# A change to a kernel

A Trainium2 kernel in raw Bass. Each change is traced through the code before it is run; then its result is given, and at the end why.

## The inputs

From the reference program:

~~~python
kernel_name = 'mk_vit_tower_d4_tok_img1024_r4_225faa'
~~~

The reference program's inputs, by name, type and shape:

~~~text
x: float32 [32, 3, 96, 96]
L0_tok_weight: float32 [256, 768]
L0_tok_class_token: float32 [1, 1, 256]
L0_tok_pos_embedding: float32 [1, 1, 256]
L0_attn_Wq: float32 [256, 256]
L0_attn_Wk: float32 [256, 256]
L0_attn_Wv: float32 [256, 256]
L0_attn_u: float32 [16, 16]
L0_attn_v: float32 [16, 16]
L0_attn_Wo: float32 [256, 256]
L0_attn_bo: float32 [256]
L0_ffn_w1: float32 [1024, 256]
L0_ffn_conv_w: float32 [1024, 1, 3]
L0_ffn_conv_b: float32 [1024]
L0_ffn_w2: float32 [256, 1024]
L1_attn_W1: float32 [256, 256]
L1_attn_b1: float32 [256]
L1_attn_W2: float32 [16, 256]
L1_attn_b2: float32 [16]
L1_attn_W3: float32 [16, 256]
L1_attn_b3: float32 [16]
L1_attn_A: float32 [256, 16]
L1_ffn_W1: float32 [4, 256, 1024]
L1_ffn_b1: float32 [4, 1024]
L1_ffn_W2: float32 [4, 1024, 256]
L1_ffn_b2: float32 [4, 256]
L1_ffn_Wu: float32 [256, 1]
L1_ffn_bu: float32 [1]
L2_attn_W_in: float32 [256, 1024]
L2_attn_conv_w: float32 [4, 1, 512]
L2_attn_conv_b: float32 [512]
L2_attn_W_x: float32 [512, 96]
L2_attn_W_dt: float32 [64, 512]
L2_attn_b_dt: float32 [512]
L2_attn_A_log: float32 [512, 16]
L2_attn_D: float32 [512]
L2_attn_W_out: float32 [512, 256]
L2_ffn_router_w: float32 [256, 16]
L2_ffn_gate_w: float32 [16, 256, 256]
L2_ffn_up_w: float32 [16, 256, 256]
L2_ffn_down_w: float32 [16, 256, 256]
L3_attn_w_ln1: float32 [256]
L3_attn_w_ln2: float32 [256]
L3_attn_W_qkvz: float32 [256, 3072]
L3_attn_W_ba: float32 [256, 16]
L3_attn_conv_w: float32 [2048, 4]
L3_attn_dt_bias: float32 [8]
L3_attn_A_log: float32 [8]
L3_attn_gate_norm_w: float32 [128]
L3_attn_W_out: float32 [1024, 256]
L3_attn_W_router: float32 [256, 8]
L3_attn_W_gate_e: float32 [8, 256, 128]
L3_attn_W_up_e: float32 [8, 256, 128]
L3_attn_W_down_e: float32 [8, 128, 256]
L3_ffn_w_ln1: float32 [256]
L3_ffn_Wq: float32 [256, 1024]
L3_ffn_Wkva: float32 [256, 64]
L3_ffn_Wkvb: float32 [32, 512]
L3_ffn_Wo: float32 [1024, 256]
L3_ffn_w_ln2: float32 [256]
L3_ffn_Wgate: float32 [256, 8]
L3_ffn_expert_bias: float32 [8]
L3_ffn_Wg: float32 [8, 256, 128]
L3_ffn_Wu: float32 [8, 256, 128]
L3_ffn_Wd: float32 [8, 128, 256]
L3_ffn_sWg: float32 [1, 256, 128]
L3_ffn_sWu: float32 [1, 256, 128]
L3_ffn_sWd: float32 [1, 128, 256]
~~~

## The kernel

This version passes the check below. Parts that the changes do not touch are left out, as marked.

~~~python
import math
from contextlib import ExitStack
import concourse.bass as bass
import numpy as np
from concourse import mybir
ALU = mybir.AluOpType
ACT = mybir.ActivationFunctionType
F32 = mybir.dt.float32
F32R = mybir.dt.float32r
BF16 = mybir.dt.bfloat16
U32 = mybir.dt.uint32
X = mybir.AxisListType.X
P = 128
B, S, D = 32, 37, 256
G = 3
TT = G * S
# ... lines 17 to 20 left out
CH = T // NCH
BANK = 512
# ... lines 23 to 39 left out
    def sb(name, shape, dt=F32):
        return stack.enter_context(nc.sbuf_tensor(name, shape, dt))
# ... lines 42 to 46 left out
    def link(ins):
        n[0] += 1
        ins.then_inc(sem, 1)
        eng.wait_ge(sem, at + n[0] + 1)
    link.count = lambda: n[0]
# ... lines 52 to 59 left out
        sb, ps = bufs(nc, stack)
# ... lines 61 to 172 left out
        sb, ps = bufs(nc, stack)
# ... lines 174 to 264 left out
                last.then_inc(s["tok_mm"], 1)
            turn(0)
            pe.wait_ge(s["tok_wq_ready"], 2)
            for i in range(1, NT):
                turn(i)
                product(i - 1)
            product(NT - 1)
        @block.vector
        def _(dve):
            link = chain(dve, s["tok_v"])
            nc.vector.memset(half[:, :], -0.5)
            nc.vector.tensor_copy(identb[:, :], ident[:, :])
            nc.vector.memset(ones[:, :], 1.0).then_inc(s["tok_half"], 1)
            dve.wait_ge(s["tok_wtot"], 2)
            link(nc.vector.tensor_scalar(wmean[:, :], pw[:, 0:1], 1.0 / (D * DIN), 1e-5, ALU.mult, ALU.max))
            link(nc.vector.reciprocal(wscale[:, :], wmean[:, :]))
            wf = w[:, :, :]
            link(nc.vector.tensor_scalar(wf, wf, wscale[:, 0:1], None, ALU.mult))
            link(nc.vector.tensor_scalar(wf, wf, ROUND, -ROUND, ALU.add, ALU.add))
            nc.vector.tensor_scalar(wq[:, :, :], wf, 1.0, -1.0, ALU.min, ALU.max).then_inc(s["tok_wq_ready"], 1)
            def largest(g):
                a, b = parts[g]
                dve.wait_ge(s[f"tok_x{g}"], 33)
                link(nc.vector.tensor_reduce(mx[:, a:b], x[:, a:b, :], X, ALU.max, apply_absolute_value=True))
                dve.wait_ge(s["tok_ss"], b + 1)
                nc.vector.tensor_scalar(ms[:, a:b], ss[:, a:b], 1.0 / DIN, 1e-6, ALU.mult, ALU.add
                                        ).then_inc(s["tok_ms"], 1)
            def scales(g):
                a, b = parts[g]
                dve.wait_ge(s["tok_r"], g + 2)
                link(nc.vector.tensor_tensor(mx[:, a:b], mx[:, a:b], r[:, a:b], ALU.mult))
                link(nc.vector.tensor_scalar(mx[:, a:b], mx[:, a:b], 1e-5, None, ALU.max))
                link(nc.vector.reciprocal(sc[:, a:b], mx[:, a:b]))
                link(nc.vector.tensor_scalar(sc[:, a:b], sc[:, a:b], 127.0, None, ALU.mult))
                link(nc.vector.tensor_scalar(inv[:, a:b], mx[:, a:b], 1.0 / 127.0, wmean[0:TT, 0:1], ALU.mult,
                                             ALU.mult))
            def scaled(i):
                one = x[:, i, :]
                nc.vector.tensor_scalar(one, one, r[:, i:i + 1], sc[:, i:i + 1], ALU.mult, ALU.mult
                                        ).then_inc(s["tok_scaled"], 1)
            def rounded(i):
                one = x[:, i, :]
                dve.wait_ge(s["tok_scaled"], i + 2)
                nc.vector.tensor_scalar(one, one, ROUND, -ROUND, ALU.add, ALU.add).then_inc(s["tok_rounded"], 1)
            def clipped(i):
                dve.wait_ge(s["tok_rounded"], i + 2)
                nc.vector.tensor_scalar(qb[:, i, :], x[:, i, :], 127.0, -128.0, ALU.min, ALU.max
                                        ).then_inc(s["tok_q_ready"], 1)
            def add(i):
                dve.wait_ge(s["tok_mm"], i + 2)
                dve.wait_ge(s["tok_base"], i + 2)
                nc.vector.scalar_tensor_tensor(h[:, i, :], po[i % 2][0:TT, 0:D], inv[:, i:i + 1], h[:, i, :], ALU.mult,
                                               ALU.add).then_inc(s["tok_hdone"], 1)
            LAG = 3
            largest(0)
            for g, (a, b) in enumerate(parts):
                scales(g)
                scaled(a)
                for i in range(a, b):
                    rounded(i)
                    if i + 1 < b:
                        scaled(i + 1)
                    clipped(i)
                    if i == a + 1 and g + 1 < len(parts):
                        largest(g + 1)
                    if i >= LAG:
                        add(i - LAG)
            for i in range(NT - LAG, NT):
                add(i)
def stage_attn0(nc, d, h, xT, ident):
    H, HG = 16, 8
    QG = 4
    NB = H // QG
    W = QG * S
    PG = (H + G - 1) // G
    with ExitStack() as stack:
        sb, ps = bufs(nc, stack)
        wq, wk, wv = (sb(f"a_w{n}", [P, KC, D]) for n in "qkv")
        wo = sb("a_wo", [G * 16, PG, D])
        bo = sb("a_bo", [TT, D])
# ... lines 345 to 350 stand in the diff
        band = sb("a_band", [TT, 2, S])
        norm_transpose(nc, "an", h, xT, ident, 1e-5, True, loads=[(x[:, :, :], d[f"a_{n}"]) for n, x in (
            ("wq", wq), ("wk", wk), ("wv", wv), ("wo", wo), ("tab", tab), ("texp", texp), ("band", band), ("uv", uv))]
            + [(x[:, :], d[f"a_{n}"]) for n, x in (("bo", bo), ("perm", perm), ("hmask", hmask), ("vmask", vmask))])
        s = sems(nc, stack, "a_zero a_qk_mm a_qk_done a_sw_mm a_sw_done a_qpad "
                            "a_qu_tile a_xrep a_kexp a_rot a_scores a_v_mm a_vexp a_probs a_max a_exp "
                            "a_turned a_summed a_pT a_pv a_oT a_out_mm a_hdone a_v1 a_v2")
        qu = sb("a_qu", [P, KC, T])
        qv = sb("a_qv", [P, KC, T + 1])
        sw = sb("a_sw", [P, KC, T + 1])
        kT = sb("a_kT", [P, KC, T])
        qum = sb("a_qum", [P, KC, G * TT])
        kexp = sb("a_kexp", [P, KC, G, HG, S])
        xrep = sb("a_xrep", [P, KC, G, G, S])
        r = [sb(f"a_r{n}", [P, KC, TT]) for n in (1, 2)]
        rt = [sb(f"a_rt{n}", [P, KC, TT]) for n in (1, 2)]
        m1 = sb("a_m1", [TT, NB, QG, S])
        m2 = sb("a_m2", [TT, NB, QG, S])
        e = sb("a_e", [TT, NB * QG, S])
        mx = sb("a_mx", [TT, H])
        sm = sb("a_sm", [TT, H])
        pT = sb("a_pTb", [TT, PG, TT])
        vexp = sb("a_vexpb", [TT, G, D])
        oT = sb("a_oTb", [G * 16, PG, TT])
        tmp = sb("a_tmp", [TT, D])
        psS = ps("a_psS", [P, NB, BANK])
        psT = ps("a_psT", [P, 2, BANK])
        psV = ps("a_psV", [P, 2, BANK])
        block = stack.enter_context(nc.Block())
        @block.tensor
        def _(pe):
            n = 0
            for w in (wq, wk):
                for c in range(KC):
                    for t in range(NCH):
                        if n >= 4:
                            pe.wait_ge(s["a_qk_done"], n - 2)
                        for k in range(KC):
                            last = nc.tensor.matmul(psS[:, n % 4, 0:CH], w[:, k, c * P:(c + 1) * P],
                                                    xT[:, k, t * CH:(t + 1) * CH], start=(k == 0), stop=(k == KC - 1))
                        last.then_inc(s["a_qk_mm"], 1)
                        n += 1
            pe.wait_ge(s["a_qk_done"], n + 1)
            for m in range(KC * NCH):
                if m >= 4:
                    pe.wait_ge(s["a_sw_done"], m - 2)
                c, t = divmod(m, NCH)
                nc.tensor.matmul(psS[:, m % 4, 0:CH], perm[:, :], qv[:, c, t * CH:(t + 1) * CH],
                                 start=True, stop=True).then_inc(s["a_sw_mm"], 1)
            pe.wait_ge(s["a_sw_done"], KC * NCH + 1)
            def scores(i):
                pe.wait_ge(s["a_qu_tile"], i + 2)
                pe.wait_ge(s["a_kexp"], i + 2)
                pe.wait_ge(s["a_rot"], i + 2)
                pe.wait_ge(s["a_summed"], i + 1)
                for g in range(NB):
                    c, o = divmod(g, 2)
                    for q in range(G):
                        nc.tensor.matmul(psS[0:TT, g, 0:W], qum[:, c, q * TT:(q + 1) * TT],
                                         kexp[:, c, q, o * QG:(o + 1) * QG, :].rearrange("p h j -> p (h j)"),
                                         start=(q == 0), stop=(q == G - 1))
                    for m in range(2):
                        last = nc.tensor.matmul(psS[0:TT, g, (m + 1) * W:(m + 2) * W], r[m][:, c, :],
                                                flat2(texp[:, o * QG:(o + 1) * QG, :]), start=True, stop=True)
                last.then_inc(s["a_scores"], 1)
            def values(i):
                pe.wait_ge(s["a_xrep"], i + 2)
                pe.wait_ge(s["a_vexp"], i + 1)
                for q in range(G):
                    for k in range(KC):
                        last = nc.tensor.matmul(psV[0:TT, q // 2, (q % 2) * D:(q % 2 + 1) * D],
                                                xrep[:, k, q, :, :].rearrange("p a j -> p (a j)"), wv[:, k, :],
                                                start=(k == 0), stop=(k == KC - 1))
                last.then_inc(s["a_v_mm"], 1)
            def turn(i):
                pe.wait_ge(s["a_probs"], i + 2)
                pe.wait_ge(s["a_hdone"], i + 1)
                for g in range(PG):
                    n = min(G, H - G * g) * S
                    last = nc.tensor.transpose(psT[0:n, g // 4, (g % 4) * TT:(g % 4 + 1) * TT],
                                               e[:, G * g:G * g + n // S, :].rearrange("p h j -> p (h j)"),
                                               ident[0:TT, 0:TT])
                last.then_inc(s["a_turned"], 1)
            def mix_values(i):
                pe.wait_ge(s["a_pT"], i + 2)
                pe.wait_ge(s["a_vexp"], i + 2)
                for g in range(PG):
                    m = min(G, H - G * g)
                    for q in range(G):
                        last = nc.tensor.matmul(psT[0:m * 16, g // 4, (g % 4) * TT + q * S:(g % 4) * TT + (q + 1) * S],
                                                vexp[0:m * S, q, g * 48:g * 48 + m * 16],
                                                pT[0:m * S, g, q * S:(q + 1) * S], start=True, stop=True)
                last.then_inc(s["a_pv"], 1)
            def project(i):
                pe.wait_ge(s["a_oT"], i + 2)
                for g in range(PG):
                    m = min(G, H - G * g) * 16
                    last = nc.tensor.matmul(psT[0:TT, 1, 0:D], oT[0:m, g, :], wo[0:m, g, :],
                                            start=(g == 0), stop=(g == PG - 1))
                last.then_inc(s["a_out_mm"], 1)
            scores(0)
            values(0)
            with pe.Fori(1, NT) as i:
                scores(i)
                turn(i - 1)
                mix_values(i - 1)
                values(i)
                project(i - 1)
            turn(NT - 1)
            mix_values(NT - 1)
            project(NT - 1)
        @block.scalar
        def _(act):
            act.wait_ge(s["a_qpad"], 2)
            for m in range(KC * NCH):
                c, t = divmod(m, NCH)
                act.wait_ge(s["a_sw_mm"], m + 2)
                nc.scalar.activation(sw[:, c, t * CH:(t + 1) * CH], psS[:, m % 4, 0:CH], ACT.Copy
                                     ).then_inc(s["a_sw_done"], 1)
            with act.Fori(0, NT) as i:
                act.wait_ge(s["a_max"], i + 2)
                act.wait_ge(s["a_turned"], i + 1)
                nc.scalar.activation(e[:, :, :], m1[:, :, :, :].rearrange("p b h j -> p (b h) j"), ACT.Exp,
                                     scale=0.25).then_inc(s["a_exp"], 1)
                act.wait_ge(s["a_turned"], i + 2)
                nc.scalar.activation(pT[:, 0:4, :].rearrange("p g t -> p (g t)"), psT[0:TT, 0, 0:4 * TT], ACT.Copy
                                     ).then_inc(s["a_v2"], 1)
                nc.scalar.activation(pT[:, 4, :], psT[0:TT, 1, 0:TT], ACT.Copy).then_inc(s["a_v2"], 1)
                nc.scalar.activation(pT[0:S, 5, :], psT[0:S, 1, TT:2 * TT], ACT.Copy).then_inc(s["a_v2"], 1)
                act.wait_ge(s["a_v2"], 3 * i + 4)
                nc.scalar.nop().then_inc(s["a_pT"], 1)
                act.wait_ge(s["a_pv"], i + 2)
                nc.scalar.activation(oT[:, 0:4, :].rearrange("p g t -> p (g t)"), psT[0:48, 0, 0:4 * TT], ACT.Copy)
                nc.scalar.activation(oT[:, 4, :], psT[0:48, 1, 0:TT], ACT.Copy)
                nc.scalar.activation(oT[0:16, 5, :], psT[0:16, 1, TT:2 * TT], ACT.Copy).then_inc(s["a_oT"], 1)
        @block.gpsimd
        def _(pool):
            nc.gpsimd.memset(qum[:, :, :], 0.0)
            nc.gpsimd.memset(qv[:, :, T:T + 1], 0.0).then_inc(s["a_zero"], 1)
            nc.gpsimd.memset(sw[:, :, T:T + 1], 0.0).then_inc(s["a_qpad"], 1)
            pool.wait_ge(s["a_zero"], 2)
            pool.wait_ge(s["a_qk_done"], 2 * KC * NCH + 1)
            with pool.Fori(0, NT) as i:
                pool.wait_ge(s["a_scores"], i + 1)
                for c in range(KC):
                    src = kT[:, c, bass.ds(i * TT, TT)].rearrange("p (q j) -> p q j", q=G)
                    for q in range(G):
                        last = nc.gpsimd.tensor_tensor(
                            kexp[:, c, q, :, :], src[:, q, :].unsqueeze(1).broadcast_to([P, HG, S]),
                            hmask[:, :].unsqueeze(2).broadcast_to([P, HG, S]), ALU.mult)
                last.then_inc(s["a_kexp"], 1)
                pool.wait_ge(s["a_v_mm"], i + 1)
                for c in range(KC):
                    for q in range(G):
                        last = nc.gpsimd.tensor_copy(xrep[:, c, q, :, :],
                                                     xT[:, c, bass.ds(i * TT + q * S, S)].unsqueeze(1)
                                                     .broadcast_to([P, G, S]))
                last.then_inc(s["a_xrep"], 1)
        @block.vector
        def _(dve):
            dve.wait_ge(s["a_zero"], 2)
            n = 0
            for w in range(2):
                for c in range(KC):
                    for t in range(NCH):
                        dve.wait_ge(s["a_qk_mm"], n + 2)
                        src = psS[:, n % 4, 0:CH]
                        at = slice(t * CH, (t + 1) * CH)
                        if w == 0:
                            nc.vector.tensor_scalar(qu[:, c, at], src, uv[:, 0, c:c + 1], None, ALU.add)
                            last = nc.vector.tensor_scalar(qv[:, c, at], src, uv[:, 1, c:c + 1], None, ALU.add)
                        else:
                            last = nc.vector.tensor_copy(kT[:, c, at], src)
                        last.then_inc(s["a_qk_done"], 1)
                        n += 1
            dve.wait_ge(s["a_qk_done"], n + 1)
            dve.wait_ge(s["a_sw_done"], KC * NCH + 1)
            def rotate(i):
                dve.wait_ge(s["a_scores"], i + 1)
                for c in range(KC):
                    for q in range(G):
                        last = nc.vector.tensor_copy(qum[:, c, q * (TT + S):q * (TT + S) + S],
                                                     qu[:, c, bass.ds(i * TT + q * S, S)])
                last.then_inc(s["a_qu_tile"], 1)
                for m in range(2):
                    at = bass.ds(i * TT + m, TT)
                    nc.vector.tensor_tensor(r[m][:, :, :], qv[:, :, at],
                                            tab[:, 2 * m:2 * m + 1, :].broadcast_to([P, KC, TT]), ALU.mult)
                    link(nc.vector.tensor_tensor(rt[m][:, :, :], sw[:, :, at],
                                                 tab[:, 2 * m + 1:2 * m + 2, :].broadcast_to([P, KC, TT]), ALU.mult))
                for m in range(2):
                    ins = nc.vector.tensor_tensor(r[m][:, :, :], r[m][:, :, :], rt[m][:, :, :], ALU.add)
                ins.then_inc(s["a_rot"], 1)
            def softmax(i):
                dve.wait_ge(s["a_scores"], i + 2)
                dve.wait_ge(s["a_exp"], i + 1)
                part = [psS[0:TT, :, m * W:(m + 1) * W].rearrange("p b (h j) -> p b h j", j=S) for m in range(3)]
                for m, dst in ((1, m1), (2, m2)):
                    last = nc.vector.tensor_tensor(dst[:, :, :, :], part[m],
                                                   band[:, m - 1:m, :].unsqueeze(1).broadcast_to([TT, NB, QG, S]),
                                                   ALU.mult)
                link(last)
                link(nc.vector.tensor_tensor(m2[:, :, :, :].rearrange("p b h j -> p b (h j)"),
# ... lines 554 to 559 stand in the diff
                sc = m1[:, :, :, :].rearrange("p b h j -> p (b h) j")
                link(nc.vector.tensor_reduce(mx[:, :], sc, X, ALU.max))
                nc.vector.tensor_tensor(sc, sc, mx[:, :].unsqueeze(2).broadcast_to([TT, H, S]),
                                        ALU.subtract).then_inc(s["a_max"], 1)
            def probs(i):
                dve.wait_ge(s["a_exp"], i + 2)
                link(nc.vector.tensor_reduce(sm[:, :], e[:, :, :], X, ALU.add))
                link(nc.vector.reciprocal(sm[:, :], sm[:, :]))
                nc.vector.tensor_tensor(e[:, :, :], e[:, :, :], sm[:, :].unsqueeze(2).broadcast_to([TT, H, S]),
                                        ALU.mult).then_inc(s["a_probs"], 1)
            def values(i):
                dve.wait_ge(s["a_v_mm"], i + 2)
                dve.wait_ge(s["a_pv"], i + 1)
                for q in range(G):
                    last = nc.vector.tensor_tensor(vexp[:, q, :], psV[0:TT, q // 2, (q % 2) * D:(q % 2 + 1) * D],
                                                   vmask[:, :], ALU.mult)
                last.then_inc(s["a_vexp"], 1)
            def add(i):
                dve.wait_ge(s["a_out_mm"], i + 2)
                link(nc.vector.tensor_tensor(tmp[:, :], psT[0:TT, 1, 0:D], bo[:, :], ALU.add))
                ht = h[:, i, :] if isinstance(i, int) else flat2(h[:, bass.ds(i, 1), :])
                nc.vector.tensor_tensor(ht, ht, tmp[:, :], ALU.add).then_inc(s["a_hdone"], 1)
            link = chain(dve, s["a_v1"])
            rotate(0)
            ROT = link.count()
            softmax(0)
            rotate(1)
            probs(0)
            values(0)
            V0 = link.count()
            V1 = V0 - ROT + 1
            with dve.Fori(1, NT - 1) as i:
                link = chain(dve, s["a_v1"], (i - 1) * V1 + V0)
                softmax(i)
                rotate(i + 1)
                probs(i)
                values(i)
                add(i - 1)
            assert link.count() == V1, link.count()
            link = chain(dve, s["a_v1"], (NT - 2) * V1 + V0)
            softmax(NT - 1)
            probs(NT - 1)
            values(NT - 1)
            add(NT - 2)
            add(NT - 1)
def layout_attn0(i, o):
    f = np.float32
    for n in "qkv":
        o[f"a_w{n}"] = cols(i[f"L0_attn_W{n}"], KC)
    wo = np.zeros((6, 48, D), f)
    wo.reshape(288, D)[:D] = i["L0_attn_Wo"]
    o["a_wo"] = wo.transpose(1, 0, 2)
    o["a_bo"] = rep(i["L0_attn_bo"])
    o["a_uv"] = np.stack([i["L0_attn_u"].reshape(KC, P).T, i["L0_attn_v"].reshape(KC, P).T], 1)
    o["a_perm"] = np.eye(P, dtype=f)[np.arange(P) ^ 8]
    freq = 1.0 / 10000.0 ** (np.arange(0, 16, 2) / 16)
    w = np.tile(freq, P // 8)[:, None]
    sine = (np.arange(P) % 16 < 8)[:, None]
    pos = np.tile(np.arange(S), G)[None, :]
    tab = []
    for a in (pos, pos + S + 1):
        tab += [np.sin(a * w), np.where(sine, 1, -1) * np.cos(a * w)]
    o["a_tab"] = np.stack(tab, 1).astype(f)
    j = np.arange(S)[None, :]
    t = np.where(sine, np.cos(j * w), np.sin(j * w))
    own = (np.arange(P)[:, None] // 16 == np.arange(8)[None, :])
    o["a_texp"] = (own[:, :, None] * t[:, None, :]).astype(f)
    o["a_hmask"] = own.astype(f)
    o["a_vmask"] = (np.arange(TT)[:, None] // S == (np.arange(D)[None, :] // 16) % G).astype(f)
    q = np.tile(np.arange(S), G)[:, None]
    o["a_band"] = np.stack([j <= q, j >= q + 2], 1).astype(f)
def stage_ffn0(nc, d, h, xT, ident):
    F = 1024
    FC = F // P
    SP = S + 2
    with ExitStack() as stack:
        sb, ps = bufs(nc, stack)
        x = sb("f_x", [TT, NT, D])
        w1 = sb("f_w1", [P, KC * F])
        w2 = sb("f_w2", [P, FC * D])
# ... lines 640 to 764 left out
        def _(dve):
# ... lines 766 to 794 left out
            NB = (B + 1) // NCH
# ... lines 796 to 875 left out
def gate1(nc, d, h, xT, ident, ahead):
    N = 16
    W = D + 2 * N
    with ExitStack() as stack:
        sb, ps = bufs(nc, stack)
        x = sb("g_x", [TT, NT, D])
        pre = sb("g_preb", [TT, NT, W])
# ... lines 883 to 888 left out
        (w, bias, _), loads = linear(sb, "gp", d["g_w"], W, d["g_bias"])
# ... lines 890 to 894 left out
        ROOM = [pg[0:TT, 0, 0:W], pg[0:TT, 1, 0:W]] + [pt[0:TT, b, 0:W] for b in (0, 1, 2, 3)]
        LATER = [pg[0:TT, 0, 0:W], pg[0:TT, 1, 0:W]] + [pt[0:TT, b, 0:W] for b in (4, 5, 0)]
# ... lines 897 to 941 left out
        def _(dve):
# ... lines 943 to 948 left out
            def biased(g):
# ... lines 950 to 954 left out
                link(nc.vector.tensor_tensor(bc[:, a:b, :], pre[:, a:b, D:D + N], pre[:, a:b, D + N:W], ALU.mult))
# ... lines 956 to 985 left out
def norm_dve(nc, dve, s, link, h, xn, small, eps, center, w=None, w_plus=0.0, scale=1.0):
# ... lines 987 to 1055 left out
def normed_experts(nc, name, h, acc, xT, ident, eps, center, w_norm, w_plus, w_dram, E, U, FC, gated, layer, extra,
# ... lines 1057 to 1072 left out
    with ExitStack() as stack:
        sb, ps = bufs(nc, stack)
# ... lines 1075 to 1099 left out
        if gated:
            m8 = sb(f"{name}_m8b", [TT, NT, 8])
            idx = sb(f"{name}_idxb", [TT, NT, 8], U32)
# ... lines 1103 to 1175 left out
        def _(pe):
# ... lines 1177 to 1188 left out
            def up(i, u, g, first=False):
                lo, hi = GROUPS[g]
                N = (hi - lo) * TT
# ... lines 1192 to 1259 left out
        def _(act):
# ... lines 1261 to 1268 left out
            def main(i, u, m):
                g, f = divmod(m, FC)
                lo, hi = GROUPS[g]
                N = (hi - lo) * TT
# ... lines 1273 to 1334 left out
        def _(dve):
# ... lines 1336 to 1436 left out
            def unit(i, u, g, before):
                lo, hi = GROUPS[g]
                N = (hi - lo) * TT
# ... lines 1440 to 1486 left out
def turned_experts(nc, d, h, xT, ident, w0, w0_in):
# ... lines 1488 to 1497 left out
    with ExitStack() as stack:
        sb, ps = bufs(nc, stack)
# ... lines 1500 to 1621 left out
        def _(act):
# ... lines 1623 to 1640 left out
            def main(m):
                e, g = units[m // FC]
                N = COLS[g][1] - COLS[g][0]
# ... lines 1644 to 1648 left out
            def high(m):
                N = hid(m).stop - hid(m).start
# ... lines 1651 to 1667 left out
        def _(dve):
# ... lines 1669 to 1712 left out
            def low(m):
                N = hid(m).stop - hid(m).start
# ... lines 1715 to 1745 left out
        sb, ps = bufs(nc, stack)
# ... lines 1747 to 1763 left out
def stage_scan(nc, d, h, xT, ident):
    DI, R, N, K = 512, 64, 16, 4
    C = DI // P
    SP = S + K - 1
    NB = (B + 1) // NCH
    W = C * CH
    with ExitStack() as stack:
        sb, ps = bufs(nc, stack)
# ... lines 1772 to 2112 left out
def capacity_experts(nc, d, x, xT, layer, tables, w, w_in, w_dram, h, ident):
# ... lines 2114 to 2121 left out
    with ExitStack() as stack:
        sb, ps = bufs(nc, stack)
# ... lines 2124 to 2133 left out
        idx = sb("mt_idxb", [TT, NT, 8], U32)
# ... lines 2135 to 2143 left out
        rows = sb("mt_rowsb", [P, J, E], U32)
        w2 = sb("mt_w2", [TT, NT, 2])
        slot = sb("mt_slotb", [TT, NT, 2])
        slot_idx = sb("mt_slot_idx", [TT, NT, 2], U32)
# ... lines 2148 to 2444 left out
        sb, _ = bufs(nc, stack)
# ... lines 2446 to 2473 left out
def stage_delta(nc, d, h, xT, ident):
    HK, HV, DK, K = 4, 8, 128, 4
# ... lines 2476 to 2480 left out
    with ExitStack() as stack:
        sb, ps = bufs(nc, stack)
# ... lines 2483 to 2688 left out
        with ExitStack() as inner:
# ... lines 2690 to 2700 left out
            W = HV * TT
            gm = [heads_view(first, u * W, TT) for u in range(2)]
            ex = [heads_view(first, (2 + u) * W, TT) for u in range(2)]
            rm = [first[0:TT, 4 * W + u * W2:4 * W + (u + 1) * W2].rearrange("p (c x) -> p c x", c=HK) for u in range(2)]
            am = [heads_view(first, (5 + r) * W, TT) for r in range(AM)]
# ... lines 2706 to 2710 left out
            tr = [heads_view(second, r * W, TT) for r in range(TR)]
            vb, ub, sq, core = (heads_view(second, TR * W + n * HV * DK, DK) for n in range(4))
            cT = [heads_view(second, TR * W + 4 * HV * DK + n * W, TT, P) for n in range(2)]
            pr = [second[:, TR * W + 2 * HV * DK:TR * W + 4 * HV * DK], first[:, (2 + ZR) * HV * DK:]]
# ... lines 2715 to 2803 left out
            def _(pool):
# ... lines 2805 to 2820 left out
                nc.gpsimd.memset(second[0:TT, 0:TR * W], 0.0).then_inc(s["do_clear"], 1)
# ... lines 2822 to 3103 left out
        sb, ps = bufs(nc, stack)
# ... lines 3105 to 3127 left out
def latent_attention(nc, d, h, r, xT, ident):
    H, HD, LAT = 16, 64, 32
    C = H * HD // P
    GG = H * LAT // P
# ... lines 3132 to 3136 left out
    with ExitStack() as stack:
        sb, ps = bufs(nc, stack)
# ... lines 3139 to 3150 left out
        with ExitStack() as inner:
# ... lines 3152 to 3157 left out
            wq = sb2("lp_wq", [P, KC, H * HD])
# ... lines 3159 to 3309 left out
        with ExitStack() as inner:
# ... lines 3311 to 3319 left out
            psS = ps2("la_psS", [P, 4, BANK])
# ... lines 3321 to 3327 left out
            def _(pe):
                def scores(u):
# ... lines 3330 to 3332 left out
                    for j in range(4):
                        c = u % 2 * 4 + j
                        for a in range(2):
                            at = slice(a * HD, (a + 1) * HD)
                            last = nc.tensor.matmul(psS[0:R, u % 2 * 2 + a, j * R:(j + 1) * R], q[at, c, lo:lo + R],
# ... lines 3338 to 3413 left out
            def _(dve):
                link = chain(dve, s["v"], -1)
                def softmax(u):
# ... lines 3417 to 3421 left out
                    nc.vector.tensor_tensor(
                        sc[0:R, u % 2, :, :, 0:R],
                        psS[0:R, u % 2 * 2:u % 2 * 2 + 2, 0:4 * R].rearrange("p a (j t) -> p a j t", t=R),
# ... lines 3425 to 3451 left out
        sb, ps = bufs(nc, stack)
# ... lines 3453 to 3458 left out
        sb, _ = bufs(nc, stack)
# ... lines 3460 to 3530 left out
        sb, _ = bufs(nc, stack)
# ... lines 3532 to 3581 left out
~~~

## The check

Each version is built for the chip and then run in the instruction-level simulator with its race detector on. The run must end, and the outputs must be finite and agree with the reference within bounds. A version can fail by a data race, a semaphore race, a deadlock, NaN or inf, wrong values, a read of memory that it has not written, or a refusal by the build. The simulator fills memory that was never written with NaN and refuses most reads of bytes that still belong to an earlier tile.

## Change 1, to the kernel above

~~~diff
--- before.py
+++ after.py
@@ -345,6 +345,7 @@
         uv = sb("a_uv", [P, 2, KC])
         perm = sb("a_perm", [P, P])
         tab = sb("a_tab", [P, 4, TT])
+        bandu = sb("a_bandu", [TT, 2, S], U32)
         texp = sb("a_texp", [P, HG, S])
         hmask = sb("a_hmask", [P, HG])
         vmask = sb("a_vmask", [TT, D])
@@ -554,6 +555,7 @@
                                              m2[:, :, :, :].rearrange("p b h j -> p b (h j)"),
                                              psS[0:TT, :, 0:W], ALU.add))
                 nc.vector.nop().then_inc(s["a_summed"], 1)
+                nc.vector.copy_predicated(m2[:, :, :, :].rearrange("p b h j -> p (b h) j"), bandu[:, 0:1, :].broadcast_to([TT, H, S]), psS[0:TT, :, 0:W].rearrange("p b (h j) -> p b h j", j=S).rearrange("p b h j -> p (b h) j") if False else m1[:, :, :, :].rearrange("p b h j -> p (b h) j"))
                 link(nc.vector.tensor_tensor(m1[:, :, :, :].rearrange("p b h j -> p (b h j)"),
                                              m1[:, :, :, :].rearrange("p b h j -> p (b h j)"),
                                              m2[:, :, :, :].rearrange("p b h j -> p (b h j)"), ALU.add))
~~~

### Trace

1. The diff has two hunks.
   - Hunk one allocates SBUF buffer `bandu`, `[TT, 2, S]` U32, between `tab` and `texp`.
   - Hunk two adds a vector `copy_predicated` in `softmax(i)`, after the `a_summed` nop. It writes `m2`, reads `bandu[:, 0:1, :]` as mask and `m1` as data, and carries no semaphore.

2. Space. `bandu` takes 2·37·4 = 296 bytes per partition. Among the large visible buffers are `qu`, `qv`, `sw` and `kT` at about 2·1221·4 = 9.8 KB each, `kexp` about 7 KB, and `m1`, `m2`, `e` 16·37·4 = 2368 bytes each. The growth is small, so space is no concern.

3. Which data operand is taken? The expression is `psS... if False else m1...`. The conditional covers the whole third argument, so the data is `m1` viewed as `[111, 16, 37]`. The PSUM branch is never evaluated. After the nop's `a_summed`, `scores(i+1)` may refill `psS`, but the new instruction does not touch PSUM. No bank conflict arises from it.

4. Are shapes and engine legal? Output is `[111, 16, 37]`, mask `[111, 1, 37]` broadcast to `[111, 16, 37]`, data `[111, 16, 37]`. `U32` is defined at the top, and the data and output are both F32. The SBUF operands are whole-tensor views with 111 partitions, so they start in the same quadrant. No refusal shows in the printed lines.

5. Who writes `bandu`? The `loads` list in `norm_transpose` names `("band", band)` and no `bandu`. `layout_attn0` writes `o["a_band"]` only. No DMA, memset or copy in the printed stage writes the name. The mask is therefore whatever bytes lie there. Earlier stages used `bufs(nc, stack)` with their own stacks, so these bytes may hold an earlier stage's data or the NaN fill. The allocation addresses are left out. Most nonzero words make the predicate true, and then `m2` takes `m1`.

6. Effect of such a mask: the link before leaves `m2 = m2 + psS[.., 0:W]`, and the next add forms `m1 + m2`. Where the mask is true, the sum becomes `2*m1`, losing the content scores. So values would be wrong even if the read itself were allowed.

7. Ordering before the added instruction, trip 0. `link(last)` waits for the second band product; the first is ahead of it on the same vector queue. The `m2` add then goes through `link`, which does `ins.then_inc(sem, 1)` and `eng.wait_ge(sem, at + n[0] + 1)`. Thus `m1` and `m2` are complete before `copy_predicated` reads `m1` and writes `m2`. This side closes.

8. Ordering after it. The next vector instruction is `link(nc.vector.tensor_tensor(m1..., m1..., m2..., ALU.add))`, which reads the `m2` just written. Is there a wait between? The added line has neither `link` nor `then_inc`, and no `wait_ge` stands between them. The `link` around the add waits only after the add has been issued. The Trainium skill's VectorE page states that the drain does not make a same-engine read-after-write safe, and that AWS's compiler treats one as needing a semaphore. The add may therefore read stale tail elements of `m2`. Its write to `m1` also follows the unfinished read of `m1`.

9. Does a later trip order it? In `Fori(1, NT - 1)`, trips 1 to 9, and in the last `softmax(10)`, the same adjacent pair occurs. The link values are unchanged because the added line increments nothing: `V1` stays equal to `link.count()`, so the assertion holds and no wait is starved. No deadlock results, and no semaphore gains a rival increment.

10. Weighing. Two faults stand: the mask with no writer, and the unordered write and read of `m2` between adjacent vector instructions. The second follows from printed lines on every schedule, starting at `softmax(0)`. The first becomes a detected bad read only if those bytes were never written by earlier stages that shared the space, which the left-out addresses decide; otherwise it gives wrong values later. The forecast is a data race on `m2`, with a read of unwritten memory as the nearest alternative.

Verdict before the run: it fails with a data race (chance of passing: 3 in 100).

### Result

The version read memory that it had not written, or went out of bounds.

~~~text
RuntimeError: Attempt to read data for sbuf tensor a_bandu (id: 38) accessed memory that's potentially conflicting with
  - tok_ones (line 41, 
~~~

## Trying a fix

Step 5 found this: `a_bandu` (id 38) has no writer, and its bytes still belong to `tok_ones`; the message is cut after line 41. A converted copy of `band` supplies it. Steps 6 and 8 require merging before the content add, with links around the copy.

~~~diff
--- before.py
+++ after.py
@@ -552,9 +552,12 @@
                                                    ALU.mult)
                 link(last)
+                link(nc.vector.copy_predicated(m2[:, :, :, :].rearrange("p b h j -> p (b h) j"),
+                                               bandu[:, 0:1, :].broadcast_to([TT, H, S]),
+                                               m1[:, :, :, :].rearrange("p b h j -> p (b h) j")))
                 link(nc.vector.tensor_tensor(m2[:, :, :, :].rearrange("p b h j -> p b (h j)"),
                                              m2[:, :, :, :].rearrange("p b h j -> p b (h j)"),
                                              psS[0:TT, :, 0:W], ALU.add))
                 nc.vector.nop().then_inc(s["a_summed"], 1)
-                nc.vector.copy_predicated(m2[:, :, :, :].rearrange("p b h j -> p (b h) j"), bandu[:, 0:1, :].broadcast_to([TT, H, S]), psS[0:TT, :, 0:W].rearrange("p b (h j) -> p b h j", j=S).rearrange("p b h j -> p (b h) j") if False else m1[:, :, :, :].rearrange("p b h j -> p (b h) j"))
+                link(nc.vector.memset(m1[:, :, :, :], 0.0))
                 link(nc.vector.tensor_tensor(m1[:, :, :, :].rearrange("p b h j -> p (b h j)"),
                                              m1[:, :, :, :].rearrange("p b h j -> p (b h j)"),
@@ -583,4 +586,5 @@
                 nc.vector.tensor_tensor(ht, ht, tmp[:, :], ALU.add).then_inc(s["a_hdone"], 1)
             link = chain(dve, s["a_v1"])
+            link(nc.vector.tensor_copy(bandu[:, :, :], band[:, :, :]))
             rotate(0)
             ROT = link.count()
~~~

`bandu` is now written before `rotate(0)`, and the link orders it before every read. The bands are disjoint, so copying `m1` into `m2` where `j <= q` equals their sum. Clearing `m1` afterwards keeps the last add from counting it twice. `softmax` gains one link in both `V0` and the loop, and the setup link enters both `ROT` and `V0`, so the assertion holds. Remaining risks are the `U32` conversion and the broadcast mask. Chance of passing: 88 in 100.

The patched version passed the check.

The pass bears out the `band` copy as the missing writer, and that copy cures the bad read; the version was not run on a chip. No run tested the link around `copy_predicated` alone. The forecast's "`softmax` gains one link" is false: it gains two, from the copy and the clear, and the assertion still holds. The patch moves the copy before the content add, and the last add now only adds zeros.

## Why change 1 failed

The rule that decides is the check's: most reads of bytes that still belong to an earlier tile are refused, this mask read among them. Before the change `softmax` took its masks from `band`, which the `loads` list fills, so every mask read had a writer.

The unwaited write of `m2` before the add that reads it is a second hazard, which no run showed.

A chip would be harmed: leftover nonzero words in the mask would select `m1`, and the sum would become twice `m1` (not run).

The trace in hindsight. Step 5 found the missing writer. Step 10 then misranked it with "The first becomes a detected bad read only if those bytes were never written by earlier stages". The check says it also "refuses most reads of bytes that still belong to an earlier tile". Bytes left by an earlier stage, the case that the step let through with "otherwise it gives wrong values later", are therefore refused too. Step 6 stands, since it speaks of the case "even if the read itself were allowed".

Order was also missed: the mask is read by `copy_predicated` itself, while the write-then-read pair in step 8 needs the following add. The bad read comes first.

Step 8's hazard stands by the rule it cites, but the failing run stopped on the mask, and the patched version put a link around the copy together with the other edits, so no report of that race was seen. Step 9's "trips 1 to 9" assumes that `NT` is 11, whose definition is not printed.

To carry over. When a change adds a buffer and a read of it, look for a load or an instruction that writes the bytes before they are read. If none exists, this check refuses most such reads, those of bytes that still belong to an earlier tile included; that refusal comes before any race with a later instruction.
